# State-space scan layer, short-axis attention and capacity-limited expert layer over token rows

A Trainium2 kernel in raw Bass, and a series of changes to it. Each change is traced through the code, then its result is given.

The first phase walks 49 groups of 256 token rows through projection, normalisation, a state-space scan, a residual sum and a second normalisation. Its steps are software-pipelined: in step k an engine works on groups k, k-1, k-3 and so on, and `run` emits some steps unrolled and the rest in a loop of six steps per trip. The Activation engine rounds operands to a high part, the Vector engine or Pool subtracts to get the low part, and the Tensor engine's `product` sums three partial products in PSUM. Small rings of slots hold the intermediates, and counting semaphores such as `u_hi`, `u_lo`, `s_hi`, `s_lo` and `y_done` order each write against the reads of the slot. Later phases run attention, send rows into expert bins, apply one folded matrix per expert and scatter the results.

## The inputs

The reference program's inputs, by name, type and shape:

~~~text
x: float32 [64, 3, 224, 224]
L0_tok_W: float32 [256, 768]
L0_tok_b: float32 [256]
L0_attn_log_A: float32 [256]
L0_attn_W_B: float32 [256, 256]
L0_attn_b_B: float32 [256]
L0_attn_W_C: float32 [256, 256]
L0_attn_b_C: float32 [256]
L0_attn_W_D: float32 [256, 256]
L0_attn_b_D: float32 [256]
L0_attn_log_dt: float32 [1]
L0_ffn_in_proj_w: float32 [768, 256]
L0_ffn_in_proj_b: float32 [768]
L0_ffn_out_proj_w: float32 [256, 256]
L0_ffn_out_proj_b: float32 [256]
L0_ffn_ln1_g: float32 [256]
L0_ffn_ln1_b: float32 [256]
L0_ffn_ln2_g: float32 [256]
L0_ffn_ln2_b: float32 [256]
L0_ffn_wg: float32 [256, 8]
L0_ffn_w1: float32 [8, 256, 1024]
L0_ffn_b1: float32 [8, 1024]
L0_ffn_w2: float32 [8, 1024, 256]
L0_ffn_b2: float32 [8, 256]
~~~

## The kernel

This version passes the check below. Parts that the changes do not touch are left out, as marked.

~~~python
import concourse.bass as bass
from concourse import mybir
from contextlib import ExitStack
F32 = mybir.dt.float32
F32R = mybir.dt.float32r
BF16 = mybir.dt.bfloat16
I32 = mybir.dt.int32
ALU = mybir.AluOpType
ACT = mybir.ActivationFunctionType
AX_X = mybir.AxisListType.X
P = 128
L, N = 64, 196
S = L * N
D = 256
FT = D // P
KP = 768
KT = KP // P
H, HD = 4, 64
HS = HD + 1
NE, FF = 8, 1024
FK = FF // P
CAP = S // NE
EPS = 1e-5
G = 2 * P
NG = S // G
BIN = S + P
BINS = NE * BIN
TILES = 6 * -(-(S // P + NE) // 6)
FOLD = 6
ROW = 2 * D + 2
OFF_GATE, OFF_S = 2 * D, 2 * D + 1
FAR = float(2 * S)
W_TOK = 0
W_B = W_TOK + KT * D
W_C = W_B + FT * D
W_D = W_C + FT * D
W_QKV = W_D + FT * D
W_OUT = W_QKV + FT * 3 * D
WCOLS = W_OUT + FT * D
class At:
    def __init__(self, t, c, u=2):
        self.t, self.c, self.u = t, c, u
    def back(self, s):
        return At(self.t, self.c - s, self.u)
    def n(self):
        return self.c if isinstance(self.t, int) else self.t * self.u + self.c
    def slot(self, r):
        return self.c % r
    def turn(self, r):
        return self.c // r if isinstance(self.t, int) else self.t * (self.u // r) + self.c // r
    def valid(self, count):
        return not isinstance(self.t, int) or 0 <= self.c < count
def wait(eng, sem, value, most=None):
    if isinstance(value, int):
        if most is not None:
            value = min(value, most)
        if value <= 0:
            return
    eng.wait_ge(sem, value)
def apart(eng, passed):
    eng.sem_inc(passed, 1)
def run(eng, step, first, last, lo, hi, u=2):
    for c in range(first, lo):
        step(At(0, c, u))
    with eng.Fori(0, (hi - lo) // u) as t:
        for c in range(u):
            step(At(t, lo + c, u))
    for c in range(hi, last):
        step(At(0, c, u))
def build(nc, xt, w_tok, b_tok, log_a, w_b, b_b, w_c, b_c, w_d, b_d, log_dt, w_in, b_qk, b_v, w_o, b_o,
          g1, be1, g2, be2, wg, w1t, w2, b2c, out):
    h1_dram = nc.dram_tensor("h1_dram", (S, D), F32, kind="Internal").ap()
    x2_dram = nc.dram_tensor("x2_dram", (S, D), F32, kind="Internal").ap()
    bins = nc.dram_tensor("bins", (BINS + P, ROW), F32, kind="Internal").ap()
    with ExitStack() as ctx:
        def sb(name, shape, dt=F32, c=ctx):
            return c.enter_context(nc.sbuf_tensor(name, shape, dt))
        def sem(name):
            return ctx.enter_context(nc.semaphore(name))
# ... lines 80 to 104 left out
        J = 2 * NG
# ... lines 106 to 111 left out
        with ExitStack() as pre:
# ... lines 113 to 123 left out
            ps_bo = pre.enter_context(nc.psum_tensor("ps_bo", [P, D], F32))
# ... lines 125 to 133 left out
            def _(sp):
                for i, (off, src) in enumerate(weights):
                    sp.dma_start(wf[:, off:off + src.shape[1]], src).then_inc(w_loaded[i], 16)
                for i in range(2):
                    sp.dma_start(xf[:, i, :], xt[i]).then_inc(x_loaded[i], 16)
            @blk.scalar
            def _(act):
                n = 0
                for dst, src in ((c_loga, log_a), (c_bb, b_b), (c_bqk, b_qk), (c_bv, b_v),
                                 (wg_sb[:].rearrange("p t e -> p (t e)"), wg)):
                    act.dma_start(dst, src).then_inc(c_in_sem, 16)
                act.dma_start(c_dt, log_dt.partition_broadcast(P)).then_inc(c_in_sem, 16)
                for i, (off, src) in enumerate(weights):
                    part = slice(off, off + src.shape[1])
                    act.wait_ge(w_loaded[i], 16)
                    nc.scalar.activation(wh[:, part], wf[:, part], ACT.Copy).then_inc(hi_done, 1)
                act.wait_ge(c_in_sem, 6 * 16)
                nc.scalar.activation(c_dt, c_dt, ACT.Exp).then_inc(dt_col, 1)
                nc.scalar.activation(c_a, c_loga, ACT.Exp).then_inc(dt_col, 1)
                act.wait_ge(a_arg, 1)
                nc.scalar.activation(c_a, c_a, ACT.Exp).then_inc(act_own, 1)
            @blk.gpsimd
            def _(pool):
                nc.gpsimd.iota(coli[:], [[1, P]], base=0, channel_multiplier=0).then_inc(pre_iota, 1)
                nc.gpsimd.iota(lcoli[:], [[0, 2], [1, L]], base=0, channel_multiplier=0).then_inc(pre_iota, 1)
                nc.gpsimd.iota(parti[:, 0:1], [[1, 1]], base=0, channel_multiplier=1).then_inc(pre_iota, 1)
                nc.gpsimd.iota(tmp8[:], [[-1, NE]], base=NE, channel_multiplier=0).then_inc(pre_iota, 1)
                nc.gpsimd.iota(tmpe[:], [[BIN, NE]], base=0, channel_multiplier=0).then_inc(pre_iota, 1)
                nc.gpsimd.iota(stabi[:], [[2, 2 * NG]], base=0, channel_multiplier=N).then_inc(pre_iota, 1)
                for dst, src in ((r_bcd, b_c), (r_bd, b_d), (r_bo, b_o), (r_btok, b_tok), (r_g1, g1), (r_be1, be1),
                                 (r_g2, g2), (r_be2, be2)):
                    pool.dma_start(dst, src.partition_broadcast(P)).then_inc(rows_in_sem, 16)
            @blk.tensor
            def _(pe):
                pe.wait_ge(bo_ready, 1)
                pe.wait_ge(w_loaded[5], 16)
                for t in range(FT):
                    last = nc.tensor.matmul(ps_bo[:], bvb[:, t, :], wf[:, W_OUT + t * D:W_OUT + (t + 1) * D],
                                            start=(t == 0), stop=(t == FT - 1))
                last.then_inc(bo_done, 1)
# ... lines 174 to 223 left out
                link(v.tensor_tensor(r_bo, r_bo, ps_bo[:], ALU.add))
        def product(out_ps, pairs):
            terms = [(a, b) for (ah, al), (bh, bl) in pairs for a, b in ((ah, bh), (ah, bl), (al, bh))]
            for i, (a, b) in enumerate(terms):
                last = nc.tensor.matmul(out_ps, a, b, start=(i == 0), stop=(i == len(terms) - 1))
            return last
        def both(a, b, *idx):
            return a[idx], b[idx]
        with ExitStack() as pa:
            def pb(name, shape):
                return pa.enter_context(nc.psum_tensor(name, shape, F32))
            xh, xl = sb("xh", [P, 2, KT * G], F32R, pa), sb("xl", [P, 2, KT * G], F32R, pa)
            h = sb("h", [P, 2, 2, D], F32, pa)
            hb = sb("hb", [P, 3, 2, D], F32, pa)
            u = sb("u", [P, 2, 2, D], F32, pa)
            uh, ul = sb("uh", [P, 2, FT * G], F32R, pa), sb("ul", [P, 2, FT * G], F32R, pa)
            bu = sb("bu", [P, 2, FT, G], F32, pa)
            xs = sb("xs", [P, 2, FT, G], F32, pa)
            sh, sl = sb("sh", [P, 2, FT * G], F32R, pa), sb("sl", [P, 2, FT * G], F32R, pa)
            h1o = sb("h1o", [P, 2, 2, D], F32, pa)
            x2o = sb("x2o", [P, 2, 2, D], F32, pa)
            stats, st_x = sb("stats_a", [P, 2, 6], F32, pa), sb("stats_x", [P, 2, 6], F32, pa)
            mv, mv_x = sb("mv_a", [P, 2, 2], F32, pa), sb("mv_xa", [P, 2, 2], F32, pa)
            nrm, nrm_x = sb("nrm_a", [P, 3, 2], F32, pa), sb("nrm_x", [P, 3, 2], F32, pa)
            h1b = sb("h1b", [P, 2, 2, D], F32, pa)
            w1s = sb("w1s", [P, FK * D], F32, pa)
            w2s = sb("w2s", [P, FK * D + FK], F32, pa)
            ps_h = [pb(f"ps_h{i}", [P, D]) for i in range(2)]
            ps_t = pb("ps_t", [P, FT * G])
            ps_b = pb("ps_b", [P, FT * G])
            ps_y = [pb(f"ps_y{i}", [P, 2 * D]) for i in range(2)]
# ... lines 255 to 259 left out
            sd_done, rs_done, nm_done = (sem("a_" + s) for s in ("sd_done", "rs_done", "nm_done"))
            (x_hi, x_lo, tok_done, h_done, st_done, mv_done, u_done, ut_done, u_hi, u_lo, bu_ps, bu_done,
             scan_done, s_hi, s_lo, y_done, hb_done, h1_done) = (sem("a_" + s) for s in (
                 "x_hi", "x_lo", "tok_done", "h_done", "stats_done", "meanvar_done", "u_done",
# ... lines 264 to 272 left out
            def _(sp):
                def load(m):
                    wait(sp, x_hi, m.n() - 1)
                    wait(sp, x_lo, m.n() - 1)
                    sp.dma_start(xf[:, m.slot(2), :], xt[m.n()]).then_inc(x_loaded[m.slot(2)], 16)
                def store(m):
                    wait(sp, h1b_done, m.n() + 1)
                    sp.dma_start(h1_grp[m.n()], h1b[:, m.slot(2)]).then_inc(h1_stored[m.slot(2)], 16)
                    wait(sp, x2_done, m.n() * 2 + 2)
                    sp.dma_start(x2_grp[m.n()], x2o[:, m.slot(2)]).then_inc(x2_stored[m.slot(2)], 16)
                sp.dma_start(b12[:], b2c).then_inc(fb_in, 16)
                sp.dma_start(w1s[:], w1t[0]).then_inc(w1_loaded, 16)
                sp.dma_start(w2s[:], w2[0]).then_inc(w2_loaded, 16)
                load(At(0, 2))
                def next_expert(k):
                    if k.slot(FOLD) == 4:
                        wait(sp, fold_ps, k.turn(FOLD) + 1)
                        sp.dma_start(w1s[:], w1t[k.turn(FOLD) + 1]).then_inc(w1_loaded, 16)
                    elif k.slot(FOLD) == 5:
                        wait(sp, fb_ps, k.turn(FOLD) + 1)
                        sp.dma_start(w2s[:], w2[k.turn(FOLD) + 1]).then_inc(w2_loaded, 16)
                def step(k):
                    if k.valid(FOLD * (NE - 1)):
                        next_expert(k)
                    if k.back(-3).valid(NG):
                        load(k.back(-3))
                    if k.back(4).valid(NG):
                        store(k.back(4))
                run(sp, step, 0, NG + 4, 6, 42, FOLD)
                for i in range(2):
                    sp.wait_ge(h1_stored[i], 16 * ((NG + 1 - i) // 2))
                    sp.wait_ge(x2_stored[i], 16 * ((NG + 1 - i) // 2))
            @blk.scalar
            def _(act):
                def split_x(m):
                    p = m.slot(2)
                    wait(act, x_loaded[p], (m.turn(2) + 1) * 16)
                    wait(act, tok_done, m.n() * 2 - 2)
                    nc.scalar.activation(xh[:, p, :], xf[:, p, :], ACT.Copy).then_inc(x_hi, 1)
                def split_u(m):
                    wait(act, ut_done, m.n() + 1)
                    wait(act, y_done, m.n() - 1)
                    nc.scalar.activation(uh[:, m.slot(2), :], ps_t[:], ACT.Copy).then_inc(u_hi, 1)
                def inputs(m):
                    wait(act, bu_ps, m.n() + 1)
                    wait(act, scan_done, m.n() * 2 - 2)
                    for t in range(FT):
                        nc.scalar.activation(bu[:, m.slot(2), t, :], ps_b[:, t * G:(t + 1) * G], ACT.Identity,
                                             bias=c_bbdt[:, t:t + 1], scale=c_dt).then_inc(bu_done, 1)
                def split_s(m):
                    wait(act, scan_done, m.n() * 2 + 2)
                    wait(act, y_done, m.n() - 1)
                    nc.scalar.activation(sh[:, m.slot(2), :], xs[:, m.slot(2)].rearrange("p t g -> p (t g)"),
                                         ACT.Copy).then_inc(s_hi, 1)
                def dev_h(m, s):
                    wait(act, mv_done, m.n() * 2 + s + 1)
                    nc.scalar.activation(nrm[:, 0, s:s + 1], mv[:, s, 1:2], ACT.Sqrt, bias=c_eps[:]).then_inc(sd_done, 1)
                def norm_u(m, s):
                    p = m.slot(2)
                    wait(act, nm_done, m.n() * 2 + s + 1)
                    wait(act, ut_done, m.n() - 1)
                    nc.scalar.activation(u[:, p, s, :], h[:, p, s, :], ACT.Identity, bias=nrm[:, 2, s:s + 1],
                                         scale=nrm[:, 1, s:s + 1]).then_inc(u_done, 1)
                def dev_x(m):
                    wait(act, x_mv, m.n() * 2 + 2)
                    nc.scalar.activation(nrm_x[:, 0, :], mv_x[:, :, 1], ACT.Sqrt, bias=c_eps[:]).then_inc(x_sd, 1)
                def norm_x(m):
                    p = m.slot(2)
                    wait(act, x_nm, m.n() + 1)
                    wait(act, x2_stored[p], m.turn(2) * 16)
                    for s in range(2):
                        nc.scalar.activation(x2o[:, p, s, :], h1o[:, p, s, :], ACT.Identity, bias=nrm_x[:, 2, s:s + 1],
                                             scale=nrm_x[:, 1, s:s + 1]).then_inc(x2_done, 1)
                split_x(At(0, 0))
                split_x(At(0, 1))
                def step(k):
                    for m, stage in ((k.back(3), inputs), (k.back(4), dev_x), (k.back(3), split_s),
                                     (k.back(4), norm_x), (k, lambda m: dev_h(m, 0)), (k, lambda m: norm_u(m, 0)),
                                     (k, lambda m: dev_h(m, 1)), (k.back(-2), split_x),
                                     (k, lambda m: norm_u(m, 1)), (k.back(1), split_u)):
                        if m.valid(NG):
                            stage(m)
                    if k.slot(FOLD) == 3 and k.valid(FOLD * NE):
                        e = k.turn(FOLD)
                        wait(act, fold_ps, e + 1)
                        nc.scalar.activation(w12[:, bass.ds(e, 1), :].rearrange("p a d -> p (a d)"), ps_f[:],
                                             ACT.Copy).then_inc(fold_out, 1)
                run(act, step, 0, NG + 4, 6, 42, FOLD)
            @blk.gpsimd
            def _(pool):
                def split_x(m):
                    p = m.slot(2)
                    wait(pool, x_hi, m.n() + 1)
                    wait(pool, tok_done, m.n() * 2 - 2)
                    if isinstance(m.t, int) and m.c == 2:
                        pool.wait_ge(x_lo, 2)
                    nc.gpsimd.tensor_tensor(xl[:, p, :], xf[:, p, :], xh[:, p, :].bitcast(F32),
                                            ALU.subtract).then_inc(x_lo, 1)
                def add_bias(m):
                    p = m.slot(2)
                    wait(pool, h_done, m.n() * 2 + 2)
                    wait(pool, h1_done, m.n() - 2)
                    nc.gpsimd.tensor_tensor(hb[:, m.slot(3)], h[:, p], r_bcd.unsqueeze(1).to_broadcast([P, 2, D]),
                                            ALU.add).then_inc(hb_done, 1)
                def add_out(m):
                    p = m.slot(2)
                    wait(pool, h1_done, m.n() + 1)
                    wait(pool, h1_stored[p], m.turn(2) * 16)
                    nc.gpsimd.tensor_tensor(h1b[:, p], h1o[:, p], r_be2.unsqueeze(1).to_broadcast([P, 2, D]),
                                            ALU.add).then_inc(h1b_done, 1)
                def step(k):
                    if k.valid(NG):
                        add_bias(k)
                    if k.back(-2).valid(NG):
                        split_x(k.back(-2))
                    if k.back(3).valid(NG):
                        add_out(k.back(3))
                run(pool, step, 0, NG + 3, 6, 42, FOLD)
            @blk.vector
            def _(dve):
                v = nc.vector
                def split_u(m):
                    p = m.slot(2)
                    wait(dve, u_hi, m.n() + 1)
                    wait(dve, y_done, m.n() - 1)
                    v.tensor_tensor(ul[:, p, :], ps_t[:], uh[:, p, :].bitcast(F32), ALU.subtract).then_inc(u_lo, 1)
                def scan(m, t):
                    p = m.slot(2)
                    wait(dve, bu_done, m.n() * 2 + 1 + t)
                    wait(dve, s_hi, m.n() - 1)
                    wait(dve, scan_done, m.n() * 2 - 1 + t)
                    first = isinstance(m.t, int) and m.c == 0
                    v.tensor_tensor_scan(xs[:, p, t, :], decay[:, t, bass.ds(m.n() * G % N, G)], bu[:, p, t, :],
                                         0.0 if first else xs[:, 1 - p, t, G - 1:G],
                                         ALU.mult, ALU.add).then_inc(scan_done, 1)
                def split_s(m):
                    p = m.slot(2)
                    wait(dve, s_hi, m.n() + 1)
                    wait(dve, y_done, m.n() - 1)
                    v.tensor_tensor(sl[:, p, :], xs[:, p].rearrange("p t g -> p (t g)"), sh[:, p, :].bitcast(F32),
                                    ALU.subtract).then_inc(s_lo, 1)
                def hidden(m, s):
                    p, n = m.slot(2), m.n() * 2 + s + 1
                    if s == 0:
# ... lines 417 to 419 left out
                    v.tensor_tensor(h[:, p, s, :], ps_h[s][:], r_btok, ALU.add).then_inc(h_done, 1)
                def stats_h(m, s):
                    wait(dve, h_done, m.n() * 2 + s + 1)
                    v.bn_stats(stats[:, s, :], h[:, m.slot(2), s, :]).then_inc(st_done, 1)
                def mean_h(m, s):
                    wait(dve, st_done, m.n() * 2 + s + 1)
                    wait(dve, u_done, m.n() * 2 - 2)
                    apart(dve, passed["dve"])
                    v.bn_aggr(mv[:, s, :], stats[:, s, :]).then_inc(mv_done, 1)
                def scale_h(m, s):
                    n = m.n() * 2 + s + 1
                    wait(dve, sd_done, n)
                    wait(dve, u_done, n - 2)
                    v.reciprocal(nrm[:, 1, s:s + 1], nrm[:, 0, s:s + 1]).then_inc(rs_done, 1)
                def shift_h(m, s):
                    wait(dve, rs_done, m.n() * 2 + s + 1)
                    v.scalar_tensor_tensor(nrm[:, 2, s:s + 1], mv[:, s, 0:1], -1.0, nrm[:, 1, s:s + 1], ALU.mult,
                                           ALU.mult).then_inc(nm_done, 1)
                def residual(m):
                    p = m.slot(2)
                    wait(dve, y_done, m.n() + 1)
                    wait(dve, hb_done, m.n() + 1)
                    wait(dve, h1b_done, m.n() - 1)
                    wait(dve, x2_done, m.n() * 2 - 2)
                    v.tensor_tensor(h1o[:, p], ps_y[p][:].rearrange("p (s d) -> p s d", s=2), hb[:, m.slot(3)],
                                    ALU.add).then_inc(h1_done, 1)
                def stats_x(m):
                    wait(dve, h1_done, m.n() + 1)
                    for s in range(2):
                        v.bn_stats(st_x[:, s, :], h1o[:, m.slot(2), s, :]).then_inc(x_st, 1)
                def mean_x(m):
                    wait(dve, x_st, m.n() * 2 + 2)
                    wait(dve, x2_done, m.n() * 2)
                    apart(dve, passed["dve"])
                    for s in range(2):
                        v.bn_aggr(mv_x[:, s, :], st_x[:, s, :]).then_inc(x_mv, 1)
                def scale_x(m):
                    wait(dve, x_sd, m.n() + 1)
                    v.reciprocal(nrm_x[:, 1, :], nrm_x[:, 0, :]).then_inc(x_rs, 1)
                def shift_x(m):
                    wait(dve, x_rs, m.n() + 1)
                    v.scalar_tensor_tensor(nrm_x[:, 2, :], mv_x[:, :, 0], -1.0, nrm_x[:, 1, :], ALU.mult,
                                           ALU.mult).then_inc(x_nm, 1)
                def fold_bias(k):
                    if k.slot(FOLD) == 5 and k.valid(FOLD * NE):
                        e = k.turn(FOLD)
                        wait(dve, fb_ps, e + 1)
                        if isinstance(k.t, int):
                            dve.wait_ge(fb_in, 16)
                        row = b12[0:1, bass.ds(e, 1), :].rearrange("p a d -> p (a d)")
                        v.tensor_tensor(row, ps_fb[:], row, ALU.add).then_inc(fb_out, 1)
                for m in range(2):
                    dve.wait_ge(x_hi, m + 1)
                    v.tensor_tensor(xl[:, m, :], xf[:, m, :], xh[:, m, :].bitcast(F32), ALU.subtract).then_inc(x_lo, 1)
                def of(stage, i):
                    return lambda m: stage(m, i)
                def step(k):
                    for m, stage in ((k.back(3), of(scan, 0)), (k.back(3), of(scan, 1)), (k.back(4), scale_x),
                                     (k, of(hidden, 0)), (k.back(4), shift_x), (k, of(stats_h, 0)),
                                     (k.back(3), split_s), (k, of(mean_h, 0)), (k, of(hidden, 1)),
                                     (k, of(scale_h, 0)), (k, of(stats_h, 1)), (k, of(shift_h, 0)),
                                     (k, of(mean_h, 1)), (k, of(scale_h, 1)), (k, of(shift_h, 1)),
                                     (k, fold_bias), (k.back(3), residual), (k.back(1), split_u),
                                     (k.back(3), stats_x), (k.back(3), mean_x)):
                        if m.valid(NG):
                            stage(m)
                run(dve, step, 0, NG + 4, 6, 42, FOLD)
            @blk.tensor
            def _(pe):
                def tokens(m, s):
                    p = m.slot(2)
                    if s == 0:
                        wait(pe, x_lo, m.n() + 1)
                    wait(pe, h_done, m.n() * 2 + s - 1)
                    last = product(ps_h[s][:],
                                   [(both(xh, xl, slice(None), p, slice(t * G + s * P, t * G + (s + 1) * P)),
                                     both(wh, wl, slice(None), slice(W_TOK + t * D, W_TOK + (t + 1) * D)))
                                    for t in range(KT)])
                    last.then_inc(tok_done, 1)
                def turn_u(m):
                    p = m.slot(2)
                    wait(pe, u_done, m.n() * 2 + 2)
                    wait(pe, u_lo, m.n())
                    for s in range(2):
                        for t in range(FT):
                            last = nc.tensor.transpose(ps_t[:, t * G + s * P:t * G + (s + 1) * P],
                                                       u[:, p, s, t * P:(t + 1) * P], ident[:])
                    last.then_inc(ut_done, 1)
                def inputs(m):
                    p = m.slot(2)
                    wait(pe, u_lo, m.n() + 1)
                    wait(pe, bu_done, m.n() * 2)
                    for o in range(FT):
                        last = product(ps_b[:, o * G:(o + 1) * G],
                                       [(both(wh, wl, slice(None), slice(W_B + t * D + o * P, W_B + t * D + (o + 1) * P)),
                                         both(uh, ul, slice(None), p, slice(t * G, (t + 1) * G))) for t in range(FT)])
                    last.then_inc(bu_ps, 1)
                def outputs(m):
                    p = m.slot(2)
                    wait(pe, s_lo, m.n() + 1)
                    wait(pe, h1_done, m.n() - 1)
                    for s in range(2):
                        last = product(ps_y[p][:, s * D:(s + 1) * D],
                                       [(both(a, b, slice(None), p, slice(t * G + s * P, t * G + (s + 1) * P)),
                                         both(wh, wl, slice(None), slice(w + t * D, w + (t + 1) * D)))
                                        for a, b, w in ((uh, ul, W_D), (sh, sl, W_C)) for t in range(FT)])
                    last.then_inc(y_done, 1)
                def fold(k):
                    e, c = k.turn(FOLD), k.slot(FOLD) // 2
                    if k.slot(FOLD) == 0:
                        wait(pe, w1_loaded, (e + 1) * 16)
                        wait(pe, w2_loaded, (e + 1) * 16)
                        wait(pe, fold_out, e)
                    if k.slot(FOLD) == 4:
                        wait(pe, fb_out, e)
                        if isinstance(k.t, int):
                            pe.wait_ge(fb_in, 16)
                    if k.slot(FOLD) in (0, 2):
                        for f in range(FK):
                            last = nc.tensor.matmul(ps_f[:, c * D:(c + 1) * D], w1s[:, f * D + c * P:f * D + (c + 1) * P],
                                                    w2s[:, f * D:(f + 1) * D], start=(f == 0), stop=(f == FK - 1))
                        if c == 1:
                            last.then_inc(fold_ps, 1)
                    if k.slot(FOLD) == 4:
                        for f in range(FK):
                            last = nc.tensor.matmul(ps_fb[:], w2s[:, FK * D + f:FK * D + f + 1], w2s[:, f * D:(f + 1) * D],
                                                    start=(f == 0), stop=(f == FK - 1))
                        last.then_inc(fb_ps, 1)
                def step(k):
                    if k.valid(NG):
                        tokens(k, 0)
                        tokens(k, 1)
                    if k.back(1).valid(NG):
                        turn_u(k.back(1))
                    if k.back(3).valid(NG):
                        outputs(k.back(3))
                    if k.valid(FOLD * NE):
                        fold(k)
                    if k.back(2).valid(NG):
                        inputs(k.back(2))
                run(pe, step, 0, NG + 3, 6, 48, FOLD)
        patches.close()
        with ExitStack() as pb_:
            def pb(name, shape):
                return pb_.enter_context(nc.psum_tensor(name, shape, F32))
            x2 = sb("x2", [P, 2, 2, D], F32, pb_)
            x2b = sb("x2b", [P, 2, 2, D], F32, pb_)
            xh, xl = sb("x2h", [P, FT * G], F32R, pb_), sb("x2l", [P, FT * G], F32R, pb_)
            q, kk = sb("q", [P, FT * G], F32, pb_), sb("k", [P, FT * G], F32, pb_)
            va = sb("va", [P, 2, 2, H, HS], F32, pb_)
            ss = sb("ss", [P, 2 * H, L], F32, pb_)
            eb = sb("eb", [P, H * P], F32, pb_)
            et = sb("et", [P, H * P], F32, pb_)
            o = sb("o", [P, 2, H, HD], F32, pb_)
            oh_, ol_ = sb("oTh", [P, FT * G], F32R, pb_), sb("oTl", [P, FT * G], F32R, pb_)
            z = sb("z", [P, 2, D], F32, pb_)
# ... lines 576 to 601 left out
            Q = {s: sem("b_" + s) for s in names}
# ... lines 603 to 606 left out
            def _(sp):
                def load(m):
                    p = m.slot(2)
                    wait(sp, Q["x2T"], m.n() - 1)
                    wait(sp, Q["x2b"], m.n() - 1)
                    for t in range(2):
                        sp.dma_start(x2[t * L:(t + 1) * L, p], x2_tok[t, m.n()]).then_inc(x_loaded[p], 16)
                def load_row(m):
                    p = m.slot(2)
                    wait(sp, scattered[p], m.turn(2) * 32)
                    for t in range(2):
                        sp.dma_start(rows[t * L:(t + 1) * L, p, :, D:2 * D], h1_tok[t, m.n()]).then_inc(r_loaded[p], 16)
                load(At(0, 0))
                load(At(0, 1))
                def step(k):
                    if k.back(-2).valid(NG):
                        load(k.back(-2))
                    if k.back(2).valid(NG):
                        load_row(k.back(2))
                run(sp, step, 0, NG + 2, 6, 46)
            @blk.scalar
            def _(act):
                A = nc.scalar.activation
                def o_hi(m):
                    wait(act, Q["oT"], m.n() + 1)
                    wait(act, Q["out_ps"], m.n())
                    A(oh_[:], b_2, ACT.Copy).then_inc(Q["o_hi"], 1)
                def exps(m):
                    wait(act, Q["sub"], m.n() + 1)
                    wait(act, Q["et_ps"], m.n())
                    A(eb[:], ss[:].rearrange("p c m -> p (c m)"), ACT.Exp, scale=1.0 / float(HD) ** 0.5).then_inc(Q["exp"], 1)
                def v_out(m):
# ... lines 639 to 642 left out
                    A(va[:, m.slot(2), :, :, 0:HD], b_3[:].rearrange("p (s h d) -> p s h d", s=2, h=H),
                      ACT.Copy).then_inc(Q["v_out"], 1)
                def qk_out(m, ps, dst, at, done):
                    wait(act, Q[ps], m.n() + 1)
# ... lines 647 to 651 left out
                def e_log(m):
                    wait(act, Q["dlog"], m.n() + 1)
                    A(el[:], dl[:], ACT.Exp).then_inc(Q["elog"], 1)
                def et_out(m):
                    wait(act, Q["et_ps"], m.n() + 1)
                    wait(act, Q["av_ps"], m.n())
                    A(et[:], b_1[:], ACT.Copy).then_inc(Q["et_out"], 1)
                def z_norm(m):
                    wait(act, Q["znm"], m.n() + 1)
# ... lines 661 to 664 left out
                def x_hi(m):
                    wait(act, Q["x2T"], m.n() + 1)
                    A(xh[:], b_2, ACT.Copy).then_inc(Q["x2hi"], 1)
                def y1t_out(m):
                    wait(act, Q["y1T_ps"], m.n() + 1)
                    wait(act, Q["logit_ps"], m.n())
                    A(y1t[:], b_0[:], ACT.Copy).then_inc(Q["y1T"], 1)
                def step(k):
                    for m, stage in ((k.back(3), z_norm), (k.back(2), o_hi), (k.back(1), exps), (k, v_out),
                                     (k, lambda m: qk_out(m, "q_ps", q, 0, "q_out")),
                                     (k.back(3), y1t_out), (k, lambda m: qk_out(m, "k_ps", kk, FT, "k_out")),
                                     (k.back(-1), x_hi), (k.back(1), et_out), (k.back(3), e_log)):
                        if m.valid(NG):
                            stage(m)
                run(act, step, -1, NG + 4, 6, 48)
            @blk.gpsimd
            def _(pool):
                g = nc.gpsimd
                g.memset(va[:], 1.0).then_inc(Q["ones"], 1)
                def rstd(m):
# ... lines 685 to 689 left out
                    g.tensor_tensor(rs_z[:], ve_z[:], mhalf[:], ALU.pow).then_inc(Q["zrs"], 1)
                def add_bias(m):
                    p = m.slot(2)
                    wait(pool, x_loaded[p], (m.turn(2) + 1) * 32)
                    wait(pool, Q["z"], m.n() - 1)
                    g.tensor_tensor(x2b[:, p], x2[:, p], r_bo.unsqueeze(1).to_broadcast([P, 2, D]),
                                    ALU.add).then_inc(Q["x2b"], 1)
# ... lines 697 to 702 left out
                def send(m):
# ... lines 704 to 714 left out
                    for s in range(2):
                        g.indirect_dma_start(bins, bass.IndirectOffsetOnAxis(ap=slot_i[:, p, s:s + 1], axis=0),
                                             rows[:, p, s, :], None).then_inc(scattered[p], 16)
                def step(k):
                    for m, stage in ((k.back(4), count), (k.back(4), send), (k, add_bias), (k.back(2), rstd)):
                        if m.valid(NG):
                            stage(m)
# ... lines 722 to 725 left out
            def _(dve):
                v = nc.vector
                def x_lo(m):
                    wait(dve, Q["x2hi"], m.n() + 1)
                    v.tensor_tensor(xl[:], b_2, xh[:].bitcast(F32), ALU.subtract).then_inc(Q["x2lo"], 1)
# ... lines 731 to 742 left out
                def o_norm(m):
# ... lines 744 to 748 left out
                    v.tensor_tensor(o[:], av[:, :, :, 0:HD], rinv[:].unsqueeze(3).to_broadcast([P, 2, H, HD]),
                                    ALU.mult).then_inc(Q["o"], 1)
                def residual(m):
                    p = m.slot(2)
                    wait(dve, Q["out_ps"], m.n() + 1)
# ... lines 754 to 799 left out
                def place(m):
# ... lines 801 to 807 left out
                    v.tensor_reduce(slot_f, pos[:], AX_X, ALU.add).then_inc(Q["slot"], 1)
                def step(k):
                    for m, stage in ((k.back(2), o_norm), (k.back(3), shift), (k.back(1), softmax), (k.back(3), y1),
                                     (k.back(2), o_lo), (k.back(4), place), (k.back(-1), x_lo),
                                     (k.back(3), top_logit), (k.back(3), expert), (k.back(2), residual),
                                     (k.back(3), gates), (k.back(2), mean)):
                        if m.valid(NG):
                            stage(m)
# ... lines 816 to 827 left out
            def _(pe):
                mm = nc.tensor.matmul
                def turn(dst, src, at):
                    for s in range(2):
                        for t in range(FT):
                            last = nc.tensor.transpose(dst[:, t * G + s * P:t * G + (s + 1) * P], src(s, t), ident[:])
                    return last
# ... lines 835 to 880 left out
                def turn_x(m):
                    p = m.slot(2)
                    wait(pe, x_loaded[p], (m.turn(2) + 1) * 32)
                    wait(pe, Q["o_lo"], m.n() - 2)
                    turn(b_2, lambda s, t: x2[:, p, s, t * P:(t + 1) * P], 0).then_inc(Q["x2T"], 1)
                def scores(m):
                    wait(pe, Q["q_out"], m.n() * 2 + 2)
# ... lines 888 to 921 left out
                def turn_y(m):
                    wait(pe, Q["y1"], m.n() + 1)
                    wait(pe, Q["z"], m.n() + 1)
                    p = m.slot(2)
                    turn(b_0, lambda s, t: rows[:, p, s, t * P:(t + 1) * P], 0).then_inc(Q["y1T_ps"], 1)
                def turn_o(m):
                    wait(pe, Q["o"], m.n() + 1)
                    of = o[:].rearrange("p s h d -> p s (h d)")
                    turn(b_2, lambda s, t: of[:, s, t * P:(t + 1) * P], 0).then_inc(Q["oT"], 1)
                def step(k):
                    for m, stage in ((k, values), (k.back(2), turn_o), (k, queries), (k, keys), (k.back(3), turn_y),
                                     (k.back(-1), turn_x), (k.back(1), turn_e), (k.back(3), gate),
                                     (k.back(2), project), (k, scores), (k.back(1), attend), (k.back(3), rank)):
                        if m.valid(NG):
                            stage(m)
                run(pe, step, -1, NG + 4, 6, 48)
        with ExitStack() as pc:
            def pb(name, shape):
                return pc.enter_context(nc.psum_tensor(name, shape, F32))
# ... lines 941 to 978 left out
            def _(sp):
                sp.dma_start(bins[BINS:BINS + P, :], fill[:]).then_inc(filled, 16)
                sp.wait_ge(fi_ready, 1)
                for e in range(NE // 2):
                    r = sp.value_load(fi[0:1, e:e + 1], min_val=0, max_val=BINS)
                    sp.dma_start(bins[bass.ds(r, P), :], fill[:]).then_inc(filled, 16)
                sp.wait_ge(filled, 16 * (NE + 1))
                sp.wait_ge(tab_ready, 1)
                def load(k):
                    r = sp.value_load(tab_r[0:1, bass.ds(k.n(), 1)], min_val=0, max_val=BINS)
                    wait(sp, res_s, k.n() - 5)
                    wait(sp, idx_s, k.n() - 5)
                    sp.dma_start(row[:, k.slot(6), :], bins[bass.ds(r, P), :]).then_inc(loaded[k.slot(6)], 16)
                run(sp, load, 0, TILES, 12, TILES - 6, 6)
            @blk.scalar
            def _(act):
                def y_out(k):
                    wait(act, yt_ps, k.n() + 1)
                    wait(act, mm_ps, k.n() - 1)
                    nc.scalar.activation(yt[:, k.slot(2), :], ps_t[k.slot(2)][:], ACT.Copy).then_inc(yt_out, 1)
                def dev(k):
                    p = k.slot(2)
                    wait(act, mv_s, k.n() + 1)
                    wait(act, rs_s, k.n() - 1)
                    nc.scalar.activation(ve[:, p:p + 1], mv[:, p, 1:2], ACT.Sqrt, bias=c_eps[:]).then_inc(ve_s, 1)
                def step(k):
                    for m, stage in ((k, y_out), (k.back(1), dev)):
                        if m.valid(TILES):
                            stage(m)
                act.wait_ge(fi_ready, 1)
                for e in range(NE // 2, NE):
                    r = act.value_load(fi[0:1, e:e + 1], min_val=0, max_val=BINS)
                    act.dma_start(bins[bass.ds(r, P), :], fill[:]).then_inc(filled, 16)
                run(act, step, 0, TILES + 1, 12, TILES - 6, 6)
            @blk.gpsimd
            def _(pool):
                g = nc.gpsimd
                g.iota(tix_i[:], [[1, TILES]], base=0, channel_multiplier=0).then_inc(tiota, 1)
                pool.wait_ge(kmax_ready, 1)
                g.partition_all_reduce(thr[:], kmax[:], P, bass.bass_isa.ReduceOp.max).then_inc(thr_ready, 1)
                def send(k):
                    b = k.slot(6)
                    wait(pool, loaded[b], (k.turn(6) + 1) * 16)
                    wait(pool, sent[b], k.turn(6) * 16)
                    apart(pool, passed["pool"])
                    g.tensor_copy(sidx[:, b:b + 1], row[:, b, OFF_S:OFF_S + 1]).then_inc(idx_s, 1)
                    wait(pool, res_s, k.n() + 1)
                    wait(pool, idx_s, k.n() + 1)
                    apart(pool, passed["pool"])
                    g.indirect_dma_start(out, bass.IndirectOffsetOnAxis(ap=sidx[:, b:b + 1], axis=0), res[:, b, :],
                                         None, bounds_check=S - 1, oob_is_err=False).then_inc(sent[b], 16)
                run(pool, send, 0, TILES, 12, TILES - 6, 6)
                for i in range(6):
                    pool.wait_ge(sent[i], 16 * (TILES // 6))
            @blk.vector
            def _(dve):
# ... lines 1035 to 1075 left out
                def keep(k):
# ... lines 1077 to 1079 left out
                    v.tensor_scalar(gk[:, p:p + 1], row[:, b, OFF_S:OFF_S + 1], tile_thr[:, bass.ds(k.n(), 1)],
                                    row[:, b, OFF_GATE:OFF_GATE + 1], ALU.is_lt, ALU.mult).then_inc(gk_s, 1)
                def residual(k):
                    p = k.slot(2)
                    wait(dve, mm_ps, k.n() + 1)
# ... lines 1085 to 1106 left out
                def finish(k):
# ... lines 1108 to 1111 left out
                    v.scalar_tensor_tensor(res[:, b, :], zg[:, p, :], rs[:, p:p + 1], row[:, b, D:2 * D], ALU.mult,
                                           ALU.add).then_inc(res_s, 1)
                def step(k):
                    for m, stage in ((k, keep), (k.back(1), centre), (k, residual), (k.back(1), scale), (k, stats),
                                     (k.back(1), finish), (k, mean)):
                        if m.valid(TILES):
                            stage(m)
                run(dve, step, 0, TILES + 1, 12, TILES - 6, 6)
            @blk.tensor
            def _(pe):
# ... lines 1122 to 1138 left out
                def expert(k):
# ... lines 1140 to 1147 left out
                    mm(ps_y[p][:], one_row[:], b12[0:1, bass.ds(e, 1), :].rearrange("p a d -> p (a d)"),
                       start=False, stop=True).then_inc(mm_ps, 1)
                def step(k):
                    for m, stage in ((k, turn_y), (k.back(1), expert)):
                        if m.valid(TILES):
                            stage(m)
                run(pe, step, 0, TILES + 1, 12, TILES - 6, 6)
def kernel(**inputs):
# ... lines 1156 to 1159 left out
    def blocks(w, width):
        t = w.T.reshape(-1, 128, width)
        return np.ascontiguousarray(t.transpose(1, 0, 2).reshape(128, -1))
    def cols(v):
        return np.ascontiguousarray(v.reshape(-1, 128).T)
# ... lines 1165 to 1184 left out
    for name, v in arrays.items():
        arrays[name] = np.ascontiguousarray(v)
        given[name] = nc.dram_tensor(name, v.shape, mybir.dt.from_np(v.dtype), kind="ExternalInput").ap()
    out = nc.dram_tensor("out", (S, D), F32, kind="ExternalOutput").ap()
# ... lines 1189 to 1192 left out
~~~

## The check

Each version is built for the chip and then run in the instruction-level simulator with its race detector on. The run must end, and the outputs must be finite and agree with the reference within bounds. A version can fail by a data race (a PSUM bank conflict among them), a semaphore race, a deadlock, NaN or inf, wrong values, a read of memory that it has not written, or a refusal by the build. The simulator fills memory that was never written with NaN and refuses most reads of bytes that still belong to an earlier tile.

## Change 1, to the kernel above

~~~diff
--- before.py
+++ after.py
@@ -348,8 +348,8 @@
                 def step(k):
                     for m, stage in ((k.back(3), inputs), (k.back(4), dev_x), (k.back(3), split_s),
                                      (k.back(4), norm_x), (k, lambda m: dev_h(m, 0)), (k, lambda m: norm_u(m, 0)),
-                                     (k, lambda m: dev_h(m, 1)), (k.back(-2), split_x),
-                                     (k, lambda m: norm_u(m, 1)), (k.back(1), split_u)):
+                                     (k.back(1), split_u), (k, lambda m: dev_h(m, 1)), (k.back(-2), split_x),
+                                     (k, lambda m: norm_u(m, 1))):
                         if m.valid(NG):
                             stage(m)
                     if k.slot(FOLD) == 3 and k.valid(FOLD * NE):
@@ -381,13 +381,13 @@
                     nc.gpsimd.tensor_tensor(h1b[:, p], h1o[:, p], r_be2.unsqueeze(1).to_broadcast([P, 2, D]),
                                             ALU.add).then_inc(h1b_done, 1)
                 def step(k):
-                    if k.valid(NG):
-                        add_bias(k)
                     if k.back(-2).valid(NG):
                         split_x(k.back(-2))
-                    if k.back(3).valid(NG):
-                        add_out(k.back(3))
-                run(pool, step, 0, NG + 3, 6, 42, FOLD)
+                    if k.back(1).valid(NG):
+                        add_bias(k.back(1))
+                    if k.back(4).valid(NG):
+                        add_out(k.back(4))
+                run(pool, step, 0, NG + 4, 6, 42, FOLD)
             @blk.vector
             def _(dve):
                 v = nc.vector
@@ -474,13 +474,13 @@
                 def of(stage, i):
                     return lambda m: stage(m, i)
                 def step(k):
-                    for m, stage in ((k.back(3), of(scan, 0)), (k.back(3), of(scan, 1)), (k.back(4), scale_x),
-                                     (k, of(hidden, 0)), (k.back(4), shift_x), (k, of(stats_h, 0)),
-                                     (k.back(3), split_s), (k, of(mean_h, 0)), (k, of(hidden, 1)),
+                    for m, stage in ((k.back(3), of(scan, 0)), (k.back(3), of(scan, 1)), (k.back(4), residual),
+                                     (k.back(3), split_s), (k.back(4), stats_x), (k.back(4), mean_x),
+                                     (k, of(hidden, 0)), (k.back(4), scale_x), (k, of(stats_h, 0)),
+                                     (k.back(4), shift_x), (k, of(mean_h, 0)), (k, of(hidden, 1)),
                                      (k, of(scale_h, 0)), (k, of(stats_h, 1)), (k, of(shift_h, 0)),
-                                     (k, of(mean_h, 1)), (k, of(scale_h, 1)), (k, of(shift_h, 1)),
-                                     (k, fold_bias), (k.back(3), residual), (k.back(1), split_u),
-                                     (k.back(3), stats_x), (k.back(3), mean_x)):
+                                     (k, of(mean_h, 1)), (k.back(1), split_u), (k, of(scale_h, 1)),
+                                     (k, of(shift_h, 1)), (k, fold_bias)):
                         if m.valid(NG):
                             stage(m)
                 run(dve, step, 0, NG + 4, 6, 42, FOLD)
@@ -551,12 +551,12 @@
                         tokens(k, 1)
                     if k.back(1).valid(NG):
                         turn_u(k.back(1))
-                    if k.back(3).valid(NG):
-                        outputs(k.back(3))
                     if k.valid(FOLD * NE):
                         fold(k)
                     if k.back(2).valid(NG):
                         inputs(k.back(2))
+                    if k.back(3).valid(NG):
+                        outputs(k.back(3))
                 run(pe, step, 0, NG + 3, 6, 48, FOLD)
         patches.close()
         with ExitStack() as pb_:
~~~

The change reorders stages within the steps of the Activation, Vector and Tensor engines and moves `add_bias` and `add_out` one step later on Pool. Two things are to be checked: whether `dev_x` and `split_s` on the Activation engine and `split_s` and `mean_x` on the Vector engine can all complete in program order, and whether each `split_u` wait on `y_done` is satisfied by an `outputs` call that can run.

In step 4 the Activation engine runs `inputs` of group 1, `dev_x` of group 0, then `split_s` of group 1. `wait(act, x_mv, m.n() * 2 + 2)` asks for 2, and only `mean_x` adds to `x_mv`. The Vector engine's step 4 runs the scans of group 1, `residual` of group 0, `split_s` of group 1, then `stats_x` and `mean_x` of group 0. Its `wait(dve, s_hi, m.n() + 1)` asks for 2.

`s_hi` stands at 1, from group 0 in step 3. The second increment belongs to the Activation `split_s`, behind `dev_x`. `dev_x` waits for `mean_x`, which is behind the Vector `split_s`, which waits for the Activation `split_s`. `x_mv` stays at 0 and `s_hi` at 1, so the circle is closed.

In step k, `split_u` of group k-1 needs `y_done` at k-2, which `outputs(k.back(3))` supplies without needing that `split_u`. In step 4 this is `outputs` of group 1, whose `wait(pe, s_lo, m.n() + 1)` asks for the 2 that the blocked Vector `split_s` never signals.

Verdict: it deadlocks.

Result: the version deadlocked.

~~~text
DeadlockException: Deadlock detected!
simulate(): machine quiescent with 48 timeline(s) still parked — deadlock:
  core 0 I-1170: parked on SemWait { wait: SyncWait { sync_type: semaphore, id: 134, ant_name: Some("a_x_hi"), wait_mode: sem_ge_imm, wait_value: Some(7), wait_reg: None }, receive_overhead_ns: 8 }
  core 0 I-1533: parked on SemWait { wait: SyncWait { sync_type: semaphore, id: 147, ant_name: Some("a_s_hi"), wait_mode: sem_ge_imm, wait_value: Some(2), wait_reg: None }, receive_overhead_ns: 7 }
  core 0 I-1535: parked on DeviceAcquire { device: Engine { engine: DVE, component: WAIT_STAGE }, role: OTHER, parts: DeviceParts { mask: 65535, mode: 0 } }
  core 0 I-1536: parked on DeviceAcquire { device: Engine { engine: DVE, component: WAIT_STAGE }, role: OTHER, parts: DeviceParts { mask: 65535, mode: 0 } }
[cut]
~~~

## Change 2, to the kernel above

~~~diff
--- before.py
+++ after.py
@@ -474,13 +474,13 @@
                 def of(stage, i):
                     return lambda m: stage(m, i)
                 def step(k):
-                    for m, stage in ((k.back(3), of(scan, 0)), (k.back(3), of(scan, 1)), (k.back(4), scale_x),
-                                     (k, of(hidden, 0)), (k.back(4), shift_x), (k, of(stats_h, 0)),
-                                     (k.back(3), split_s), (k, of(mean_h, 0)), (k, of(hidden, 1)),
+                    for m, stage in ((k.back(3), of(scan, 0)), (k.back(3), of(scan, 1)), (k.back(4), residual),
+                                     (k.back(3), split_s), (k.back(4), stats_x), (k.back(4), mean_x),
+                                     (k, of(hidden, 0)), (k.back(4), scale_x), (k, of(stats_h, 0)),
+                                     (k.back(4), shift_x), (k, of(mean_h, 0)), (k, of(hidden, 1)),
                                      (k, of(scale_h, 0)), (k, of(stats_h, 1)), (k, of(shift_h, 0)),
-                                     (k, of(mean_h, 1)), (k, of(scale_h, 1)), (k, of(shift_h, 1)),
-                                     (k, fold_bias), (k.back(3), residual), (k.back(1), split_u),
-                                     (k.back(3), stats_x), (k.back(3), mean_x)):
+                                     (k, of(mean_h, 1)), (k.back(1), split_u), (k, of(scale_h, 1)),
+                                     (k, of(shift_h, 1)), (k, fold_bias)):
                         if m.valid(NG):
                             stage(m)
                 run(dve, step, 0, NG + 4, 6, 42, FOLD)
~~~

The change reorders the Vector engine's step, moving `residual`, `stats_x` and `mean_x` to group `k.back(4)` near its start and `split_u` ahead of `scale_h` and `shift_h` of the second half. Two things are to be checked: whether `split_s` can receive `s_hi` before `mean_x` has signalled `x_mv`, and whether `split_u` can receive `u_hi` before the second `shift_h` has signalled `nm_done`.

In step 4 the Activation engine still runs `dev_x` of group 0 ahead of `split_s` of group 1, and `dev_x` needs `x_mv` at 2. The Vector engine now runs `split_s` of group 1, which needs `s_hi` at 2, ahead of `mean_x` of group 0. Each engine would wait for a signal that stands behind the other's wait. This is a real circle, but it lies in step 4.

In step 1 the Vector engine runs `mean_h` of group 1's second half, `split_u` of group 0, then `scale_h` and `shift_h` of that second half. `split_u` waits for `u_hi` at 1. The Activation engine's step 1 ends with `norm_u` of group 1's second half and then `split_u` of group 0. That `norm_u` waits for `nm_done` at 1 * 2 + 1 + 1 = 4.

`shift_h` has signalled 3 times: twice for group 0 and once for group 1. The fourth signal is behind the Vector `split_u`; the first `u_hi` is behind the Activation `norm_u`. Both engines stop here, three steps before the other circle.

Verdict: it deadlocks.

Result: the version deadlocked.

~~~text
DeadlockException: Deadlock detected!
simulate(): machine quiescent with 10 timeline(s) still parked — deadlock:
  Core 0: DVE waits for ACT, ACT waits for DVE.
  The program has branches, so an instruction said to be still to come may never run.
  Core 0: DVE is stuck at I-1448 (TensorTensor, kernel.py:398): a_u_hi (Sem142) is 0 and must be >= 1. ACT I-485 (Activation, kernel.py:315) would add 1, but comes 1 instruction after I-483, where ACT is stuck; 18 more instructions would add to it.
  Core 0: ACT is stuck at I-483 (Activation, kernel.py:334): a_nm_done (Sem133) is 3 and must be >= 4. DVE I-1453 (TensorScalarPtr, kernel.py:436) would add 1, but comes 3 instructions after I-1448, where DVE is stuck; 34 more instructions would add to it.
[cut]
~~~

## Change 3, to the kernel above

~~~diff
--- before.py
+++ after.py
@@ -236,7 +236,7 @@
             h = sb("h", [P, 2, 2, D], F32, pa)
             hb = sb("hb", [P, 3, 2, D], F32, pa)
             u = sb("u", [P, 2, 2, D], F32, pa)
-            uh, ul = sb("uh", [P, 2, FT * G], F32R, pa), sb("ul", [P, 2, FT * G], F32R, pa)
+            uh, ul = sb("uh", [P, 3, FT * G], F32R, pa), sb("ul", [P, 3, FT * G], F32R, pa)
             bu = sb("bu", [P, 2, FT, G], F32, pa)
             xs = sb("xs", [P, 2, FT, G], F32, pa)
             sh, sl = sb("sh", [P, 2, FT * G], F32R, pa), sb("sl", [P, 2, FT * G], F32R, pa)
@@ -311,8 +311,8 @@
                     nc.scalar.activation(xh[:, p, :], xf[:, p, :], ACT.Copy).then_inc(x_hi, 1)
                 def split_u(m):
                     wait(act, ut_done, m.n() + 1)
-                    wait(act, y_done, m.n() - 1)
-                    nc.scalar.activation(uh[:, m.slot(2), :], ps_t[:], ACT.Copy).then_inc(u_hi, 1)
+                    wait(act, y_done, m.n() - 2)
+                    nc.scalar.activation(uh[:, m.slot(3), :], ps_t[:], ACT.Copy).then_inc(u_hi, 1)
                 def inputs(m):
                     wait(act, bu_ps, m.n() + 1)
                     wait(act, scan_done, m.n() * 2 - 2)
@@ -346,10 +346,10 @@
                 split_x(At(0, 0))
                 split_x(At(0, 1))
                 def step(k):
-                    for m, stage in ((k.back(3), inputs), (k.back(4), dev_x), (k.back(3), split_s),
+                    for m, stage in ((k.back(3), inputs), (k.back(3), split_s), (k.back(4), dev_x),
                                      (k.back(4), norm_x), (k, lambda m: dev_h(m, 0)), (k, lambda m: norm_u(m, 0)),
-                                     (k, lambda m: dev_h(m, 1)), (k.back(-2), split_x),
-                                     (k, lambda m: norm_u(m, 1)), (k.back(1), split_u)):
+                                     (k.back(1), split_u), (k, lambda m: dev_h(m, 1)), (k.back(-2), split_x),
+                                     (k, lambda m: norm_u(m, 1))):
                         if m.valid(NG):
                             stage(m)
                     if k.slot(FOLD) == 3 and k.valid(FOLD * NE):
@@ -392,9 +392,9 @@
             def _(dve):
                 v = nc.vector
                 def split_u(m):
-                    p = m.slot(2)
+                    p = m.slot(3)
                     wait(dve, u_hi, m.n() + 1)
-                    wait(dve, y_done, m.n() - 1)
+                    wait(dve, y_done, m.n() - 2)
                     v.tensor_tensor(ul[:, p, :], ps_t[:], uh[:, p, :].bitcast(F32), ALU.subtract).then_inc(u_lo, 1)
                 def scan(m, t):
                     p = m.slot(2)
@@ -474,13 +474,13 @@
                 def of(stage, i):
                     return lambda m: stage(m, i)
                 def step(k):
-                    for m, stage in ((k.back(3), of(scan, 0)), (k.back(3), of(scan, 1)), (k.back(4), scale_x),
-                                     (k, of(hidden, 0)), (k.back(4), shift_x), (k, of(stats_h, 0)),
-                                     (k.back(3), split_s), (k, of(mean_h, 0)), (k, of(hidden, 1)),
+                    for m, stage in ((k.back(3), of(scan, 0)), (k.back(3), of(scan, 1)), (k.back(4), residual),
+                                     (k.back(3), split_s), (k.back(4), stats_x), (k.back(4), mean_x),
+                                     (k, of(hidden, 0)), (k.back(4), scale_x), (k, of(stats_h, 0)),
+                                     (k.back(4), shift_x), (k, of(mean_h, 0)), (k, of(hidden, 1)),
                                      (k, of(scale_h, 0)), (k, of(stats_h, 1)), (k, of(shift_h, 0)),
-                                     (k, of(mean_h, 1)), (k, of(scale_h, 1)), (k, of(shift_h, 1)),
-                                     (k, fold_bias), (k.back(3), residual), (k.back(1), split_u),
-                                     (k.back(3), stats_x), (k.back(3), mean_x)):
+                                     (k, of(mean_h, 1)), (k.back(1), split_u), (k, of(scale_h, 1)),
+                                     (k, of(shift_h, 1)), (k, fold_bias)):
                         if m.valid(NG):
                             stage(m)
                 run(dve, step, 0, NG + 4, 6, 42, FOLD)
@@ -506,7 +506,7 @@
                                                        u[:, p, s, t * P:(t + 1) * P], ident[:])
                     last.then_inc(ut_done, 1)
                 def inputs(m):
-                    p = m.slot(2)
+                    p = m.slot(3)
                     wait(pe, u_lo, m.n() + 1)
                     wait(pe, bu_done, m.n() * 2)
                     for o in range(FT):
@@ -520,9 +520,10 @@
                     wait(pe, h1_done, m.n() - 1)
                     for s in range(2):
                         last = product(ps_y[p][:, s * D:(s + 1) * D],
-                                       [(both(a, b, slice(None), p, slice(t * G + s * P, t * G + (s + 1) * P)),
+                                       [(both(a, b, slice(None), i, slice(t * G + s * P, t * G + (s + 1) * P)),
                                          both(wh, wl, slice(None), slice(w + t * D, w + (t + 1) * D)))
-                                        for a, b, w in ((uh, ul, W_D), (sh, sl, W_C)) for t in range(FT)])
+                                        for a, b, w, i in ((uh, ul, W_D, m.slot(3)), (sh, sl, W_C, p))
+                                        for t in range(FT)])
                     last.then_inc(y_done, 1)
                 def fold(k):
                     e, c = k.turn(FOLD), k.slot(FOLD) // 2
@@ -551,12 +552,12 @@
                         tokens(k, 1)
                     if k.back(1).valid(NG):
                         turn_u(k.back(1))
-                    if k.back(3).valid(NG):
-                        outputs(k.back(3))
                     if k.valid(FOLD * NE):
                         fold(k)
                     if k.back(2).valid(NG):
                         inputs(k.back(2))
+                    if k.back(3).valid(NG):
+                        outputs(k.back(3))
                 run(pe, step, 0, NG + 3, 6, 48, FOLD)
         patches.close()
         with ExitStack() as pb_:
~~~

The change gives `uh` and `ul` three slots, adjusts their indices and `y_done` waits, and reorders the Activation, Vector and Tensor steps. Two things are to be checked: whether every writer and reader of `uh` and `ul` uses the same slot per group and the `y_done` waits protect its reuse, and whether the new stage orders leave no cycle among `s_hi`, `x_mv`, `u_hi` and `nm_done`.

Activation writes `uh[:, m.slot(3), :]`; the Vector `split_u` reads that slot and writes the same slot of `ul`. `inputs` and `outputs` both index `uh` and `ul` by `m.slot(3)`, while `sh, sl` keep `p`. A loop trip advances six groups, a multiple of 3. Group m reuses group m-3's slot, and both writers wait for `y_done` at m-2, so `outputs` of group m-3 has finished. Its `inputs` was issued a step earlier, and the Trainium skill (TensorE: Matmul & The Clock Gate) states that matmuls complete in program order. That `inputs` had waited on `u_lo`, so the Vector read of `uh` is over too.

In step k both engines run `split_s` before `dev_x` or `mean_x`, so `s_hi` precedes `x_mv`. `norm_u` of half 0 needs `nm_done` at 2k+1, signalled before the Vector `split_u`. Activation's `split_u` then raises `u_hi`; its `y_done` bound, k-3, comes from the Tensor engine's step k-1. `dev_h` of half 1 needs only `mean_h`, already past, and `shift_h` raises `nm_done` to 2k+2. No circle remains among these four. Pool's `add_bias` of group k now waits for `residual` of group k-3 in Vector step k+1, which needs nothing from Pool's step k.

Verdict: it passes the check.

Result: the version passed the check.

## Change 4, on top of change 3

~~~diff
--- before.py
+++ after.py
@@ -392,9 +392,9 @@
             def _(dve):
                 v = nc.vector
                 def split_u(m):
-                    p = m.slot(3)
+                    p = m.slot(2)
                     wait(dve, u_hi, m.n() + 1)
-                    wait(dve, y_done, m.n() - 2)
+                    wait(dve, y_done, m.n() - 1)
                     v.tensor_tensor(ul[:, p, :], ps_t[:], uh[:, p, :].bitcast(F32), ALU.subtract).then_inc(u_lo, 1)
                 def scan(m, t):
                     p = m.slot(2)
~~~

The change makes the Vector engine's `split_u` index `uh` and `ul` by `m.slot(2)` and wait for one more group on `y_done`. Two things are to be checked: whether the `uh` slot it subtracts is the one the Activation engine's `split_u` filled for that group, and whether the `ul` slot it writes is the one `inputs` and `outputs` read for that group.

In the version it starts from, the Activation engine's `split_u` writes `uh[:, m.slot(3), :]`, so groups 0, 1 and 2 fill slots 0, 1 and 2. The Vector engine's `split_u` now reads `uh` at `m.slot(2)`. For group 2 it subtracts slot 0, which holds group 0's high part, from `ps_t`, which holds group 2. The low part is wrong, but those bytes have been written, so nothing stops there.

The result goes to slot 0 of `ul`, after `y_done` has reached 1. The count of `u_lo` becomes 3, which satisfies `wait(pe, u_lo, m.n() + 1)` for `inputs` of group 2 in the Tensor engine's step 4. That call takes `p = m.slot(3)`, which is 2. Its `product` runs the high weights against `uh`, then the high weights against `ul[:, 2]`.

The only writer of `ul` uses `m.slot(2)`, so it reaches slots 0 and 1 and never slot 2. The second term of the first product reads memory that was never written. `outputs` of group 2 would read the same slot, one step later.

Verdict: it reads memory that it has not written, or goes out of bounds.

Result: the version read memory that it had not written, or went out of bounds.

~~~text
RuntimeError: Attempt to read data for sbuf tensor ul (id: 52) accessed memory that's uninitialized
~~~

## Change 5, on top of change 3

~~~diff
--- before.py
+++ after.py
@@ -381,13 +381,13 @@
                     nc.gpsimd.tensor_tensor(h1b[:, p], h1o[:, p], r_be2.unsqueeze(1).to_broadcast([P, 2, D]),
                                             ALU.add).then_inc(h1b_done, 1)
                 def step(k):
-                    if k.valid(NG):
-                        add_bias(k)
                     if k.back(-2).valid(NG):
                         split_x(k.back(-2))
-                    if k.back(3).valid(NG):
-                        add_out(k.back(3))
-                run(pool, step, 0, NG + 3, 6, 42, FOLD)
+                    if k.back(1).valid(NG):
+                        add_bias(k.back(1))
+                    if k.back(4).valid(NG):
+                        add_out(k.back(4))
+                run(pool, step, 0, NG + 4, 6, 42, FOLD)
             @blk.vector
             def _(dve):
                 v = nc.vector
@@ -506,7 +506,7 @@
                                                        u[:, p, s, t * P:(t + 1) * P], ident[:])
                     last.then_inc(ut_done, 1)
                 def inputs(m):
-                    p = m.slot(3)
+                    p = m.slot(2)
                     wait(pe, u_lo, m.n() + 1)
                     wait(pe, bu_done, m.n() * 2)
                     for o in range(FT):
~~~

The change runs Pool's `add_bias` and `add_out` one step later, after `split_x`, and makes the Tensor engine's `inputs` index `uh` and `ul` by `m.slot(2)`. Two things are to be checked: whether Pool's new order still supplies `hb_done` and `h1b_done` to every stage that waits on them, and whether `inputs` reads the `uh` and `ul` slots holding its own group.

Pool's step k now runs `split_x` of group k+2, `add_bias` of group k-1 and `add_out` of group k-4. `residual` of group m stands in the Vector engine's step m+4, while its `hb_done` comes from Pool's step m+1 and its `h1b_done` bound from step m+2. `add_bias` of group m needs `residual` of group m-3, in Vector step m+1. With `NG + 4` steps all 49 groups are signalled, so this place holds.

`inputs` now takes `p = m.slot(2)`, while the Activation and Vector `split_u` write slot `m.slot(3)`. Group 2 is written to slot 2, but its `inputs` reads slot 0 of `uh` and `ul`, filled for group 0. The next writer of `uh` slot 0 is Activation's `split_u` of group 3. It waits for `ut_done` at 4 and `y_done` at 1.

In step 4 the Tensor engine issues `turn_u` of group 3, which gives that `ut_done`, and only afterwards `inputs` of group 2. `y_done` at 1 covers `outputs` of group 0 in step 3. Neither wait covers these reads, so the write to `uh` races with them.

Verdict: it fails with a data race.

Result: the version failed with a data race.

~~~text
RaceCondition: Single-core race (core 0)
WRITE(uh) without proper synchronization with prior op READ(uh) which is PE instruction #279, but this WRITE is only synchronized with PE instructions through #262.
Prior Instruction I-3053 :  PE Matmult out=[dt.float32@ps_b_set+256:[[512, 128], [1, 256]]] in=[dt.float32r@uh_set:[[1536, 128], [1, 256]], dt.float32r@wl_set+1664:[[5120, 128], [1, 128]]] start_tensor_calc=False stop_tensor_calc=False tile_size=(128, 128) tile_position=(0, 0) 
Current Instruction I-540 : ACT Activation wait:S[a_y_done]>=1 out=[dt.float32r@uh_set:[[1536, 128], [1, 512]]] in=[dt.float32@ps_t_set:[[512, 128], [1, 512]], 0, 1, 0] func=ActivationFunctionType.Copy  update:S[a_u_hi]++1
~~~

## Change 6, on top of change 3

~~~diff
--- before.py
+++ after.py
@@ -381,13 +381,13 @@
                     nc.gpsimd.tensor_tensor(h1b[:, p], h1o[:, p], r_be2.unsqueeze(1).to_broadcast([P, 2, D]),
                                             ALU.add).then_inc(h1b_done, 1)
                 def step(k):
-                    if k.valid(NG):
-                        add_bias(k)
                     if k.back(-2).valid(NG):
                         split_x(k.back(-2))
-                    if k.back(3).valid(NG):
-                        add_out(k.back(3))
-                run(pool, step, 0, NG + 3, 6, 42, FOLD)
+                    if k.back(1).valid(NG):
+                        add_bias(k.back(1))
+                    if k.back(4).valid(NG):
+                        add_out(k.back(4))
+                run(pool, step, 0, NG + 4, 6, 42, FOLD)
             @blk.vector
             def _(dve):
                 v = nc.vector
@@ -520,10 +520,9 @@
                     wait(pe, h1_done, m.n() - 1)
                     for s in range(2):
                         last = product(ps_y[p][:, s * D:(s + 1) * D],
-                                       [(both(a, b, slice(None), i, slice(t * G + s * P, t * G + (s + 1) * P)),
+                                       [(both(a, b, slice(None), p, slice(t * G + s * P, t * G + (s + 1) * P)),
                                          both(wh, wl, slice(None), slice(w + t * D, w + (t + 1) * D)))
-                                        for a, b, w, i in ((uh, ul, W_D, m.slot(3)), (sh, sl, W_C, p))
-                                        for t in range(FT)])
+                                        for a, b, w in ((uh, ul, W_D), (sh, sl, W_C)) for t in range(FT)])
                     last.then_inc(y_done, 1)
                 def fold(k):
                     e, c = k.turn(FOLD), k.slot(FOLD) // 2
~~~

The change runs Pool's `add_bias` and `add_out` one step later, after `split_x`, and makes `outputs` index `uh`, `ul`, `sh` and `sl` alike by `m.slot(2)`. Two things are to be checked: whether `outputs` reads the `uh` and `ul` slots holding its own group, and whether Pool's later stages still signal `hb_done` and `h1b_done` for all groups without a circular wait.

`outputs` now reads `uh` and `ul` at `p`, which is `m.slot(2)`, while both `split_u` stages write at `m.slot(3)`. Groups 0 and 1 agree. `outputs` of group 2 reads slot 0, which by then holds group 3, because `inputs` of group 3 has already waited for `u_lo` at 4. That is a wrong value, but an ordered read, so it would show only when results are compared.

Activation's `split_u` of group 6 writes slot 0 of `uh`. It waits for `ut_done` at 7 and `y_done` at 4, which covers `outputs` of groups 0 to 3. In step 7 the Tensor engine issues `turn_u` of group 6, then `inputs` of group 5, then `outputs` of group 4. The last of these reads slot 4 % 2 = 0 of `uh`. It follows the `turn_u` that releases the writer and lies outside the `y_done` count, so the write races with the read.

Pool's `add_bias` of group m runs in step m+1 and `add_out` in step m+4. They wait on `hidden` of step m and on `residual` of Vector steps m+1 and m+4, so `NG + 4` steps signal all 49 groups without a circle.

Verdict: it fails with a data race.

Result: the version failed with a data race.

~~~text
RaceCondition: Single-core race (core 0)
WRITE(uh) without proper synchronization with prior op READ(uh) which is PE instruction #520, but this WRITE is only synchronized with PE instructions through #506.
Prior Instruction I-3368 :  PE Matmult out=[dt.float32@ps_y0_set:[[512, 128], [1, 256]]] in=[dt.float32r@wl_set+2560:[[5120, 128], [1, 256]], dt.float32r@uh_set:[[1536, 128], [1, 128]]] start_tensor_calc=False stop_tensor_calc=False tile_size=(128, 128) tile_position=(0, 0) 
Current Instruction I-687 : ACT Activation wait:S[a_y_done]>=R[Activation_tmp_584] out=[dt.float32r@uh_set:[[1536, 128], [1, 512]]] in=[dt.float32@ps_t_set:[[512, 128], [1, 512]], 0, 1, 0] func=ActivationFunctionType.Copy  update:S[a_u_hi]++1
~~~
